# A change to a kernel

A Trainium2 kernel in raw Bass. Each change is traced through the code before it is run; then its result is given, and at the end why.

## The inputs

From the reference program:

~~~python
kernel_name = 'mk_gnn_preln_d2_gnn_r64_73597c'
_drawn_inputs = setup_inputs
def setup_inputs(seed: int=0):
    np.random.seed(seed)
    _w = jnp.asarray
    def _rec_inputs():
        import jax
        import jax.numpy as jnp
        _gk = jax.random.key(seed)
        x = -0.000202 + 1 * jax.random.normal(jax.random.fold_in(_gk, 1), (100000, 128), jnp.float32)
        src = jax.random.randint(jax.random.fold_in(_gk, 2), (50000,), 0, 100000, jnp.int32)
        dst = jax.random.randint(jax.random.fold_in(_gk, 3), (50000,), 0, 100000, jnp.int32)
        _o = jnp.argsort(dst, stable=True)
        src = src[_o]
        dst = dst[_o]
        edge_type_200 = jax.random.randint(jax.random.fold_in(_gk, 13), (50000,), 0, 200, jnp.int32)
        return (x, src, dst, edge_type_200)
    x, src, dst, edge_type_200 = _rec_inputs()
    def _L0_gnn_setup():
        import jax, jax.numpy as jnp
        import numpy as np
        N = 50000
        E = 500000
        R = 200
        DIN = 128
        DREL = 128
        DOUT = 128
        SLOPE = 0.01
        key = jax.random.key(seed)
        ks = jax.random.split(key, 6)
        x = jax.random.normal(ks[0], (N, DIN), dtype=jnp.float32)
        relation_embedding = jax.random.normal(ks[1], (R, DREL), dtype=jnp.float32)
        edge_index = jax.random.randint(ks[2], (2, E), 0, N, dtype=jnp.int32)
        edge_type = jax.random.randint(ks[3], (E,), 0, R, dtype=jnp.int32)
        W1 = jax.random.normal(ks[4], (2 * DIN + DREL, DOUT), dtype=jnp.float32) * 0.05
        b1 = jnp.zeros((DOUT,), dtype=jnp.float32)
        w2 = jax.random.normal(ks[5], (DOUT,), dtype=jnp.float32) * 0.05
        return {'x': x, 'relation_embedding': relation_embedding, 'W1': W1, 'b1': b1, 'w2': w2, 'edge_index': edge_index, 'edge_type': edge_type}
    _L0_gnn_all = _L0_gnn_setup()
    _L0_gnn_in = {k: v for k, v in _L0_gnn_all.items() if k in ('relation_embedding', 'W1', 'b1', 'w2')}
    del _L0_gnn_all
    def _L1_gnn_setup():
        import jax, jax.numpy as jnp
        import numpy as np
        N_NODES = 100000
        N_EDGES = 25000
        D_FEAT = 128
        key = jax.random.key(seed)
        k1, k2, k3 = jax.random.split(key, 3)
        feats = jax.random.normal(k1, (N_NODES, D_FEAT), dtype=jnp.float32)
        src = jax.random.randint(k2, (N_EDGES,), 0, N_NODES, dtype=jnp.int64)
        dst = jax.random.randint(k3, (N_EDGES,), 0, N_NODES, dtype=jnp.int64)
        return {'feats': feats, 'src': src, 'dst': dst}
    _L1_gnn_all = _L1_gnn_setup()
    _L1_gnn_in = {k: v for k, v in _L1_gnn_all.items() if k in ()}
    del _L1_gnn_all
    return {'x': x, 'src': src, 'dst': dst, 'edge_type_200': edge_type_200, 'L0_gnn_relation_embedding': _L0_gnn_in['relation_embedding'], 'L0_gnn_W1': _L0_gnn_in['W1'], 'L0_gnn_b1': _L0_gnn_in['b1'], 'L0_gnn_w2': _L0_gnn_in['w2']}
def setup_inputs(seed=0):
    import zlib
    import numpy as np
    out = dict(_drawn_inputs(seed))
    spreads = {'L0_gnn_b1': (0.0, 0.1)}
    factors = {'L0_gnn_w2': 6.054}
    for name, (base, spread) in spreads.items():
        noise = np.random.default_rng([zlib.crc32(name.encode()), seed]).standard_normal(out[name].shape)
        drawn = base * np.exp(spread * noise) if base else spread * noise
        out[name] = jnp.asarray(drawn.astype(out[name].dtype))
    for name, factor in factors.items():
        out[name] = (out[name] * factor).astype(out[name].dtype)
    return out
~~~

## The kernel

This version passes the check below. Parts that the changes do not touch are left out, as marked.

~~~python
import concourse.bass as bass
from concourse import mybir
from contextlib import ExitStack
P = 128
D = 128
GS = 16
BG = 4
NBLK = GS // BG
EPS = 1e-5
SLOPE = 0.01
FAR = float(2.0 ** 100)
SKIP = float(2 ** 20)
OFF = 200.0
def wait(engine, semaphore, value):
    if isinstance(value, int) and value <= 0:
        return
    engine.wait_ge(semaphore, value)
class At:
    def __init__(self, i, k):
# ... lines 20 to 25 stand in the diff
        self.n = 0
    def mark(self, instruction):
        self.n += 1
        instruction.then_inc(self.semaphore, 1)
    def settle(self):
        self.engine.wait_ge(self.semaphore, self.done + self.n)
    def then(self, instruction):
        self.mark(instruction)
        self.settle()
def gnn_two_layers(nc, x, src_e, dst_e, typ_e, rel, w1, b1, w2, out):
    f32, bf16, i32, u32 = mybir.dt.float32, mybir.dt.bfloat16, mybir.dt.int32, mybir.dt.uint32
    ALU, ACT, AX = mybir.AluOpType, mybir.ActivationFunctionType, mybir.AxisListType.X
# ... lines 38 to 40 left out
    RB = R - P
    NSB = -(-N // (GS * P))
    NG = NSB * GS
    NK = -(-NG // P)
    LOOPS = (NSB - 1) // 4
    assert NSB == 4 * LOOPS + 1 and EC % 4 == 0
    TAIL = N - (NSB - 1) * GS * P
    TG, TR = TAIL // P, TAIL % P
# ... lines 49 to 55 left out
    with ctx:
        def sb(name, shape, dt):
            return ctx.enter_context(nc.sbuf_tensor(name, shape, dt))
        def pb(name, shape, dt):
            return ctx.enter_context(nc.psum_tensor(name, shape, dt))
        def sem(name):
            return ctx.enter_context(nc.semaphore(name))
        ident = sb("ident", [P, P], f32)
        row = sb("row", [P, P], f32)
# ... lines 65 to 70 left out
        ones = sb("ones", [P, 1], f32)
# ... lines 72 to 83 left out
        has_t = sb("has_t", [P, NG], f32)
        xn = sb("xn", [P, 4, GS, D], f32)
        xe = sb("xe", [P, 2, GS, D], f32)
        an = sb("an", [P, 2, BG, D], f32)
        ae = sb("ae", [P, 2, BG, D], f32)
        heT = sb("heT", [P, 2, BG * P], f32)
        hnT = sb("hnT", [P, 2, GS * P], f32)
        cs = sb("cs", [P, 2, GS, D + 1], f32)
        sel = sb("sel", [P, 2, BG, P], f32)
# ... lines 93 to 96 left out
        selT = sb("selT", [P, 2, GS * P], bf16)
        scn = sb("scn", [GS, 2, 4, P], f32)
        plc = sb("plc", [P, 2, GS], f32)
        idx = sb("idx", [P, 4, GS], u32)
        qc = sb("qc", [P, 2, BG * D], f32)
        lr = sb("lr", [P, 2, BG * D], f32)
        st = sb("st", [P, 2 * GS, 6], f32)
        tiny = sb("tiny", [P, 12, 2 * GS], f32)
# ... lines 105 to 118 stand in the diff
        y_p = pb("y_p", [P, 2, BG * D], f32)
# ... lines 120 to 126 stand in the diff
        k_dve = sem("k_dve")
        k_pe = sem("k_pe")
        k_start = sem("k_start")
        k_startl = sem("k_startl")
        k_gat = [sem(f"k_gat{i}") for i in range(2)]
        k_free = sem("k_free")
        k_idx = sem("k_idx")
        k_tr = sem("k_tr")
        k_out = [sem(f"k_out{i}") for i in range(2)]
        k_rows = sem("k_rows")
        with ExitStack() as ctx1:
# ... lines 138 to 156 left out
            first = lr[:, 0, 0:NK].bitcast(i32)
# ... lines 158 to 169 left out
            def _(sp):
# ... lines 171 to 188 left out
            def _(pool):
# ... lines 190 to 208 left out
                for a in range(4):
                    steps.then(g.affine_select(out=fold[:, :], in_=fold[:, :], compare_op=ALU.not_equal, fill=1.0,
                                               base=-32 * a, pattern=[[-1, 32]], channel_multiplier=1))
# ... lines 212 to 220 left out
            def _(pe):
# ... lines 222 to 225 left out
                for c in range(4):
                    pe.wait_ge(k_idx, c + 1)
                    for j in range(CH // 4 + (CH % 4 > 0)):
                        w = min(4, CH - 4 * j)
                        last = nc.tensor.matmul(hist_p[0:32 * w, 0:32 * w],
# ... lines 231 to 248 left out
            def _(dve):
# ... lines 250 to 291 left out
                for k in range(NK):
                    i = k % 2
                    dve.wait_ge(k_gat[i], 48 * (k // 2 + 1))
                    wait(dve, k_out[i], 48 * (k // 2))
# ... lines 296 to 306 left out
                    v.tensor_scalar(m[:, 0:2, :], m[:, 2:4, :], 1.0, FAR, ALU.subtract, ALU.mult)
                    v.tensor_tensor(idf[i], idf[i], srf[i], ALU.add).then_inc(k_rows, 1)
                    dve.wait_ge(k_pe, k + 2)
                    v.tensor_copy(idx_t[:, k * P:(k + 1) * P], c_p[:, i, 0:P])
                    v.tensor_copy(plc_t[:, k * P:(k + 1) * P], c_p[:, i, P:2 * P]).then_inc(k_free, 1)
                dve.wait_ge(k_free, NK)
                for i in range(2):
                    dve.wait_ge(k_out[i], 48 * ((NK + 1 - i) // 2))
                v.memset(xe[:, :, :, :], 0.0)
                v.memset(rows[:, :, :], 0.0)
# ... lines 317 to 342 stand in the diff
                half = GS // 2
                return [(a[bass.ds(t.n * GS * P + h * half * P, half * P), :].rearrange("(g p) d -> p g d", p=P),
                         h * half, (h + 1) * half, P) for h in range(2)]
            at = (NSB - 1) * GS * P
            parts = []
            if TG:
                half = TG // 2
                for g0, g1 in ((0, half), (half, TG)):
                    parts.append((a[at + g0 * P:at + g1 * P, :].rearrange("(g p) d -> p g d", p=P), g0, g1, P))
# ... lines 352 to 356 left out
        def _(sp):
            def done(L, n):
                if L is L1:
                    wait(sp, L1.x1, n)
                elif not (isinstance(n, int) and n <= 0):
                    sp.wait_ge(L2.yfree, 2 + NBLK * n)
            def load_x(L, a, t, tail=False):
                wait(sp, L.stored[t.slot4], 32 * t.round4)
                first, second, *rest = nodes_of(a, t, tail)
                for r_rows, r0, r1, r_np in rest:
                    sp.dma_start(xn[0:r_np, t.slot4, r0:r1, :], r_rows).then_inc(L.rest_in, 16)
                    sp.wait_ge(L.rest_in, 16)
                for rows_, g0, g1, np_ in (first, second):
                    sp.dma_start(xn[0:np_, t.slot4, g0:g1, :], rows_).then_inc(L.x_in[t.slot4], 16)
            def load_idx(L, t):
                wait(sp, L.gathered[t.slot2], 256 * (t.round2 - 1))
                sp.dma_start(idx[:, t.slot4, :], idx_t[:, bass.ds(t.n * GS, GS)]).then_inc(L.idx_in[t.slot4], 16)
            def load_rows(L, n, t):
                done(L, t.n - 1)
                sp.sem_inc(L.row_turns, 1)
                sp.dma_start(plc[:, t.slot2, :], plc_t[:, bass.ds(t.n * GS, GS)]).then_inc(L.rows_in[t.slot2], 16)
# ... lines 378 to 388 left out
            def layer(L, n, a, to):
# ... lines 390 to 394 left out
                def turn(i, k, last=False):
                    store(L, to, At(i, k))
                    if not last or k < 2:
                        load_x(L, a, At(i, k + 3), tail=last and k == 1)
                        load_idx(L, At(i, k + 3))
                    if not last or k < 3:
                        load_rows(L, n, At(i, k + 2))
# ... lines 402 to 409 left out
                for s in range(4):
                    sp.wait_ge(L.stored[s], 32 * LOOPS + (16 * NTAIL if s == 0 else 0))
            sp.wait_ge(k_free, NK + 1)
            layer(L1, 1, x, x1_d)
            layer(L2, 2, x1_d, out)
        @block.gpsimd
        def _(pool):
            def gather(L, a, t):
                wait(pool, L.idx_in[t.slot4], 16 * (t.round4 + 1))
                wait(pool, L.ae, NBLK * (t.n - 1))
                pool.sem_inc(L.turns, 1)
                for j in range(GS):
                    nc.gpsimd.indirect_dma_start(out=xe[:, t.slot2, j, :], out_offset=None, in_=a,
                                                 in_offset=bass.IndirectOffsetOnAxis(ap=idx[:, t.slot4, j:j + 1], axis=0),
# ... lines 424 to 460 stand in the diff
                steps.then(v.tensor_tensor(m2, st[:, :, 2], st[:, :, 5], ALU.add))
# ... lines 462 to 659 stand in the diff
            def messages(t, q):
                L = L1
                pe.wait_ge(L.he, NBLK * t.n + q + 1)
                pe.wait_ge(L.oh, t.n + 1)
                wait(pe, L.cs, NBLK * t.n + q)
                for j in range(BG):
                    s = slice((q * BG + j) * P, (q * BG + j + 1) * P)
                    to = c_p[:, j // 2, (j % 2) * (D + 1):(j % 2 + 1) * (D + 1)]
                    mm(to, heT[:, q % 2, j * P:(j + 1) * P], w1a[:, :], start=True, stop=False)
                    for part in range(3):
                        mm(to, ota[:, t.slot2, s], rel3[:, 0, part, :], start=False, stop=False)
                    for part in range(3):
                        last = mm(to, otb[0:RB, t.slot2, s], rel3[0:RB, 1, part, :], start=False, stop=part == 2)
                last.then_inc(L.c, 1)
            def aggregate1(m, q):
                L = L1
                pe.wait_ge(L.sel, NBLK * m.n + q + 1)
                pe.wait_ge(L.yfree, NBLK * m.n + q + 1)
                for j in range(BG):
# ... lines 679 to 688 stand in the diff
                tr(bT_p, sc[:, 2, :], ident[:, :]).then_inc(L1.bT, 1)
# ... lines 690 to 698 stand in the diff
                    last = mm(sn_p[:, g:g + 1], hnT[:, t.slot2, g * P:(g + 1) * P], ub[:, :], start=True, stop=True)
                last.then_inc(L.sn, 1)
            def destination_scores(t):
                L = L1
                pe.wait_ge(L.sn3, t.n + 1)
                wait(pe, L.b, t.n)
# ... lines 705 to 763 stand in the diff
    from concourse.bass_utils import run_bass_kernel_spmd
    nc = bacc.Bacc("TRN2", target_bir_lowering=False, num_devices=1)
    n_edges, n_nodes = src.shape[0], x.shape[0]
    width = -(-(n_edges + P) // (4 * P)) * 4 * P
    def padded(a, end):
        return np.concatenate([a, np.full(width - n_edges, end, a.dtype)]).reshape(1, width)
    arrays = {"x": np.ascontiguousarray(x), "src": padded(src, 0), "dst": padded(dst, 2 * n_nodes),
# ... lines 771 to 777 left out
~~~

## The check

Each version is built for the chip and then run in the instruction-level simulator with its race detector on. The run must end, and the outputs must be finite and agree with the reference within bounds. A version can fail by a data race, a semaphore race, a deadlock, NaN or inf, wrong values, a read of memory that it has not written, or a refusal by the build. The simulator fills memory that was never written with NaN and refuses most reads of bytes that still belong to an earlier tile.

## Change 1, to the kernel above

~~~diff
--- before.py
+++ after.py
@@ -20,6 +20,52 @@
         self.n = 4 * i + k
         self.slot4, self.round4 = k % 4, i + k // 4
         self.slot2, self.round2 = k % 2, 2 * i + k // 2
+class Semaphores:
+    def __init__(self, sem, n):
+        def several(name, count):
+            return [sem(f"{name}{s}_{n}") for s in range(count)]
+        self.x_in = several("x_in", 4)
+        self.rest_in = sem(f"rest_in_{n}")
+        self.idx_in = several("idx_in", 4)
+        self.rows_in = several("rows_in", 2)
+        self.gathered = several("gathered", 2)
+        self.stored = several("stored", 4)
+        self.turns = sem(f"turns_{n}")
+        self.row_turns = sem(f"row_turns_{n}")
+        self.var = sem(f"var_{n}")
+        self.ln = sem(f"ln_{n}")
+        self.rstd0 = sem(f"rstd0_{n}")
+        self.rstd = sem(f"rstd_{n}")
+        self.ae = sem(f"ae_{n}")
+        self.an = sem(f"an_{n}")
+        self.sel = sem(f"sel_{n}")
+        self.y = sem(f"y_{n}")
+        self.yfree = sem(f"yfree_{n}")
+        self.x1 = sem(f"x1_{n}")
+        self.first = sem(f"first_{n}")
+        self.second = sem(f"second_{n}")
+        if n == 2:
+            return
+        self.tn = sem("tn")
+        self.te = sem("te")
+        self.hn = sem("hn")
+        self.he = sem("he")
+        self.oh = sem("oh")
+        self.c = sem("c")
+        self.cs = sem("cs")
+        self.sn = sem("sn")
+        self.split = sem("split")
+        self.sn3 = sem("sn3")
+        self.sd = sem("sd")
+        self.b = sem("b")
+        self.bT = sem("bT")
+        self.d = sem("d")
+        self.w = sem("w")
+        self.al = sem("al")
+        self.alT = sem("alT")
+        self.qc = sem("qc")
+        self.has_turns = sem("has_turns")
+        self.has = sem("has")
 class Steps:
     def __init__(self, engine, semaphore, done):
         self.engine, self.semaphore, self.done = engine, semaphore, done
@@ -105,14 +151,17 @@
         rstd0 = sb("rstd0", [P, 2 * GS], f32)
         lnv = sb("lnv", [P, 2 * GS], f32)
         var = sb("var", [P, 2 * GS], f32)
-        rstd = sb("rstd", [P, 2 * GS], f32)
-        nbias = sb("nbias", [P, 2 * GS], f32)
+        rstd = sb("rstd", [P, 2, 2 * GS], f32)
+        nbias = sb("nbias", [P, 2, 2 * GS], f32)
         sn3 = sb("sn3", [P, GS, 3], bf16)
         snr = sb("snr", [P, 2, GS], f32)
         sc = sb("sc", [P, 3, GS], f32)
         rows = sb("rows", [P, 8, P], f32)
         alpha = sb("alpha", [P, 2, GS], f32)
-        has = sb("has", [P, GS], f32)
+        half = sb("half", [P, GS, 64], bf16)[:, :, :]
+        quarter = sb("quarter", [P, GS, 32], bf16)[:, :, :]
+        some = sb("some", [P, 2, GS, 16], bf16)
+        has = sb("has", [P, 2, GS], f32)
         tn_p = pb("tn_p", [P, BG * P], f32)
         te_p = pb("te_p", [P, 2, BG * P], f32)
         c_p = pb("c_p", [P, 2, 512], f32)
@@ -120,7 +169,6 @@
         s_p = pb("s_p", [P, 512], f32)
         sn_p, sd_p = s_p[:, 0:GS], s_p[:, GS:4 * GS]
         bT_p, alT_p = s_p[0:GS, 64:64 + P], s_p[:, 192:192 + GS]
-        has_p = s_p[:, 256:256 + 16 * NBLK].rearrange("p (q c) -> p q c", c=16)
         k_in = sem("k_in")
         k_const = sem("k_const")
         k_pool = sem("k_pool")
@@ -317,26 +365,7 @@
                 for i in range(4):
                     last = v.memset(xn[:, i, :, :], 0.0)
                 last.then_inc(k_free, 1)
-        class Layer:
-            pass
-        layers = []
-        for n in (1, 2):
-            y = Layer()
-            for name in ("var", "rstd0", "rstd", "an", "ae", "tn", "te", "hn", "he", "oh", "c", "cs", "sn", "sn3", "sd",
-                         "b", "bT", "d", "w", "al", "alT", "sel", "y", "qc", "yfree", "x1", "act", "first", "second", "split", "hasr"):
-                if n == 1 or name in ("var", "rstd0", "rstd", "ae", "an", "sel", "y", "yfree", "x1", "act", "first", "second"):
-                    y.__dict__[name] = sem(f"{name}_{n}")
-            y.turns = sem(f"turns_{n}")
-            y.row_turns = sem(f"row_turns_{n}")
-            y.rest_in = sem(f"rest_in_{n}")
-            y.x_in = [sem(f"x_in{s}_{n}") for s in range(4)]
-            y.idx_in = [sem(f"idx_in{s}_{n}") for s in range(4)]
-            y.rows_in = [sem(f"rows_in{s}_{n}") for s in range(2)]
-            y.gathered = [sem(f"gathered{s}_{n}") for s in range(2)]
-            y.stored = [sem(f"stored{s}_{n}") for s in range(4)]
-            layers.append(y)
-        L1, L2 = layers
-        NROWS = {1: 4, 2: 1}
+        L1, L2 = Semaphores(sem, 1), Semaphores(sem, 2)
         block = ctx.enter_context(nc.Block())
         def nodes_of(a, t, tail):
             if not tail:
@@ -424,37 +453,69 @@
                                                  bounds_check=last_row, oob_is_err=False).then_inc(L.gathered[t.slot2], 16)
             pool.wait_ge(k_free, NK + 1)
             last_row = nc.gpsimd.to_reg(N - 1)
+            def nodes_with_edges(t):
+                pool.wait_ge(L1.oh, t.n + 1)
+                wait(pool, L1.x1, t.n - 1)
+                pool.sem_inc(L1.has_turns, 1)
+                marks = selT[:, t.slot2, :].rearrange("p (g s) -> p g s", s=P)
+                for level, to in enumerate((half, quarter, some[:, t.slot2, :, :])):
+                    n = to.shape[2]
+                    nc.gpsimd.tensor_tensor(to, marks[:, :, 0:n], marks[:, :, n:2 * n], ALU.max).then_inc(L1.has, 1)
+                    pool.wait_ge(L1.has, 3 * t.n + level + 1)
+                    marks = to
             for L, a in ((L1, x), (L2, x1_d)):
                 if L is L2:
                     for s in range(4):
                         pool.wait_ge(L1.stored[s], 32 * LOOPS + (16 * NTAIL if s == 0 else 0))
                 for k in range(5):
                     gather(L, a, At(0, k))
+                    if L is L1 and k >= 2:
+                        nodes_with_edges(At(0, k - 2))
                 with nc.gpsimd.Fori(1, LOOPS) as i:
                     for k in range(1, 5):
                         gather(L, a, At(i, k))
+                        if L is L1:
+                            nodes_with_edges(At(i, k - 2))
+                if L is L1:
+                    nodes_with_edges(At(LOOPS, -1))
+                    nodes_with_edges(At(LOOPS, 0))
         h2 = hnT[:, :, :].rearrange("p s (g d) -> p s g d", g=GS)
         own = cs[:, :, :, 0:D]
-        def run(engine_fori, first, second):
-            first(At(0, 0), None)
-            for k in range(1, 5):
-                first(At(0, k), At(0, k - 1))
+        def run(engine_fori, turn):
+            turn(At(0, 0), None, None)
+            for k in range(4):
+                turn(At(0, k + 1), At(0, k), At(0, k - 1) if k else None)
             with engine_fori(1, LOOPS) as i:
-                for k in range(1, 5):
-                    first(At(i, k), At(i, k - 1))
-            second(At(LOOPS, 0))
+                for k in range(4):
+                    turn(At(i, k + 1), At(i, k), At(i, k - 1))
+            turn(None, At(LOOPS, 0), At(LOOPS, -1))
+            turn(None, None, At(LOOPS, 0))
         @block.vector
         def _(dve):
             v = nc.vector
-            def stats(L, n, t, k_first):
-                steps = Steps(dve, L.first, k_first * t.n)
-                dve.wait_ge(L.x_in[t.slot4], 32 * (t.round4 + 1))
-                for j in range(GS):
-                    v.bn_stats(st[:, GS + j, :], xn[:, t.slot4, j, :])
-                dve.wait_ge(L.gathered[t.slot2], 256 * (t.round2 + 1))
-                for j in range(GS):
-                    last = v.bn_stats(st[:, j, :], xe[:, t.slot2, j, :])
-                steps.then(last)
+            SOFT = 9
+            K_FIRST = {1: 6, 2: 7}
+            K_SECOND = SOFT + NBLK
+            def stats_some(L, t, part):
+                if t is None:
+                    return
+                if part == 0:
+                    dve.wait_ge(L.x_in[t.slot4], 32 * (t.round4 + 1))
+                if part == 4:
+                    dve.wait_ge(L.gathered[t.slot2], 256 * (t.round2 + 1))
+                for j in range(part % 4 * BG, part % 4 * BG + BG):
+                    if part < 4:
+                        v.bn_stats(st[:, GS + j, :], xn[:, t.slot4, j, :])
+                    else:
+                        last = v.bn_stats(st[:, j, :], xe[:, t.slot2, j, :])
+                if part == 7:
+                    last.then_inc(L.first, 1)
+            def variances(L, n, t):
+                if t is None:
+                    return
+                steps = Steps(dve, L.first, K_FIRST[n] * t.n)
+                steps.n = 1
+                steps.settle()
                 msum, dm, m2, dm2, m2e = (tiny[:, c, :] for c in range(5))
                 v.tensor_tensor(msum, st[:, :, 1], st[:, :, 4], ALU.add)
                 v.tensor_tensor(dm, st[:, :, 1], st[:, :, 4], ALU.subtract)
@@ -462,198 +523,241 @@
                 v.scalar_tensor_tensor(dm2, dm, 0.25, dm, ALU.mult, ALU.mult)
                 steps.then(v.tensor_scalar(m2e, m2, 1.0 / D, EPS, ALU.mult, ALU.add))
                 v.tensor_tensor(var[:, :], dm2, m2e, ALU.add).then_inc(L.var, 1)
+            def factors(L, n, t):
+                if t is None:
+                    return
+                steps = Steps(dve, L.first, K_FIRST[n] * t.n)
+                steps.n = 3
                 dve.wait_ge(L.rstd0, t.n + 1)
-                t0, t1 = tiny[:, 5, :], tiny[:, 6, :]
+                msum, t0, t1 = tiny[:, 0, :], tiny[:, 5, :], tiny[:, 6, :]
+                r = rstd[:, t.slot2, :]
                 steps.then(v.tensor_tensor(t0, var[:, :], rstd0[:, :], ALU.mult))
                 steps.then(v.scalar_tensor_tensor(t1, t0, -0.5, rstd0[:, :], ALU.mult, ALU.mult))
-                wait(dve, L.ae, NBLK * t.n)
+                wait(dve, L.ae, NBLK * (t.n - 1))
+                wait(dve, L.an, NBLK * (t.n - 1))
                 if n == 2:
-                    wait(dve, L.an, NBLK * t.n)
                     v.tensor_scalar(tiny[:, 7, 0:GS], has_t[:, bass.ds(t.n * GS, GS)], -1.0, 1.0, ALU.mult, ALU.add)
-                steps.then(v.scalar_tensor_tensor(rstd[:, :], t1, 1.5, rstd0[:, :], ALU.add, ALU.mult))
+                steps.then(v.scalar_tensor_tensor(r, t1, 1.5, rstd0[:, :], ALU.add, ALU.mult))
                 if n == 2:
-                    steps.then(v.tensor_tensor(rstd[:, GS:2 * GS], rstd[:, GS:2 * GS], tiny[:, 7, 0:GS], ALU.mult))
-                v.scalar_tensor_tensor(nbias[:, :], msum, -0.5, rstd[:, :], ALU.mult, ALU.mult).then_inc(L.rstd, 1)
-                assert steps.n == k_first, steps.n
-            def first1(t, m):
+                    steps.then(v.tensor_tensor(r[:, GS:2 * GS], r[:, GS:2 * GS], tiny[:, 7, 0:GS], ALU.mult))
+                v.scalar_tensor_tensor(nbias[:, t.slot2, :], msum, -0.5, r, ALU.mult, ALU.mult).then_inc(L.rstd, 1)
+                assert steps.n == K_FIRST[n], steps.n
+            def one_hots(t):
+                if t is None:
+                    return
                 L = L1
-                stats(L, 1, t, 6)
-                dve.wait_ge(L.rstd, t.n + 1)
-                for q in range(NBLK):
-                    wait(dve, L.tn, NBLK * t.n + q - 1)
-                    for j in range(BG):
-                        g = q * BG + j
-                        last = v.tensor_scalar(an[:, q % 2, j, :], xn[:, t.slot4, g, :], rstd[:, GS + g:GS + g + 1],
-                                               nbias[:, GS + g:GS + g + 1], ALU.mult, ALU.add)
-                    last.then_inc(L.an, 1)
                 dve.wait_ge(L.rows_in[t.slot2], 64 * (t.round2 + 1))
                 wait(dve, L.sd, t.n - 1)
+                wait(dve, L.c, NBLK * (t.n - 1))
+                wait(dve, L.has, 3 * (t.n - 1))
                 v.tensor_scalar(ota[:, t.slot2, :], tyr[:, t.slot2, :], col[:, 0:1], None, ALU.is_equal)
                 v.tensor_scalar(otb[:, t.slot2, :], tyr[:, t.slot2, :], col[:, 1:2], None, ALU.is_equal)
                 v.tensor_scalar(selT[:, t.slot2, :], plr[:, t.slot2, :], col[:, 0:1], None, ALU.is_equal).then_inc(L.oh, 1)
-                if m is not None:
-                    second1(m)
-                steps = Steps(dve, L.split, 3 * t.n)
-                dve.wait_ge(L.sn, t.n + 1)
+            def split_scores(t):
+                if t is None:
+                    return
+                steps = Steps(dve, L1.split, 3 * t.n)
+                dve.wait_ge(L1.sn, t.n + 1)
                 steps.then(v.tensor_copy(sn3[:, :, 0], sn_p))
                 steps.then(v.tensor_tensor(snr[:, 0, :], sn_p, sn3[:, :, 0], ALU.subtract))
                 steps.then(v.tensor_copy(sn3[:, :, 1], snr[:, 0, :]))
-                v.tensor_tensor(sn3[:, :, 2], snr[:, 0, :], sn3[:, :, 1], ALU.subtract).then_inc(L.sn3, 1)
-            SOFT = 8
-            K_SECOND = SOFT + NBLK
-            def second1(m):
+                v.tensor_tensor(sn3[:, :, 2], snr[:, 0, :], sn3[:, :, 1], ALU.subtract).then_inc(L1.sn3, 1)
+            mF, mB, d, w, sF, sB, rc, al = (rows[0:GS, c, :] for c in range(8))
+            def scores(m, steps):
                 L = L1
-                steps = Steps(dve, L.second, K_SECOND * m.n)
                 sd, b0, b = sc[:, 0, :], sc[:, 1, :], sc[:, 2, :]
                 dve.wait_ge(L.sd, m.n + 1)
                 dve.wait_ge(L.cs, NBLK * (m.n + 1))
                 steps.then(v.tensor_reduce(sd, sd_p.rearrange("p (g a) -> p g a", a=3), AX, ALU.add))
                 steps.then(v.tensor_tensor(b0, sd, cs[:, m.slot2, :, D], ALU.add))
                 v.scalar_tensor_tensor(b, b0, SLOPE, b0, ALU.mult, ALU.max).then_inc(L.b, 1)
-                dve.wait_ge(L.bT, m.n + 1)
-                mF, mB, d, w, sF, sB, rc, al = (rows[0:GS, c, :] for c in range(8))
+            def maxima(m, steps):
+                dve.wait_ge(L1.bT, m.n + 1)
                 reset = scn[:, m.slot2, :, :]
                 steps.then(v.tensor_tensor_scan(mF, reset[:, 0, :], bT_p, -FAR, ALU.add, ALU.max))
                 steps.then(v.tensor_tensor_scan(mB[:, ::-1], reset[:, 1, ::-1], mF[:, ::-1], -FAR, ALU.add, ALU.max))
-                v.tensor_tensor(d, bT_p, mB, ALU.subtract).then_inc(L.d, 1)
-                dve.wait_ge(L.w, m.n + 1)
+                v.tensor_tensor(d, bT_p, mB, ALU.subtract).then_inc(L1.d, 1)
+            def weights(m, steps):
+                dve.wait_ge(L1.w, m.n + 1)
+                reset = scn[:, m.slot2, :, :]
                 steps.then(v.tensor_tensor_scan(sF, reset[:, 2, :], w, 0.0, ALU.mult, ALU.add))
                 steps.then(v.tensor_tensor_scan(sB[:, ::-1], reset[:, 3, ::-1], sF[:, ::-1], 0.0, ALU.mult, ALU.max))
                 steps.then(v.reciprocal(rc, sB))
-                v.tensor_tensor(al, w, rc, ALU.mult).then_inc(L.al, 1)
+                v.tensor_tensor(al, w, rc, ALU.mult).then_inc(L1.al, 1)
+            def select(L, m, q):
+                if q >= 2:
+                    dve.wait_ge(L.y, NBLK * m.n + q - 1)
+                for j in range(BG):
+                    g = q * BG + j
+                    if L is L1:
+                        last = v.tensor_scalar(sel[:, q % 2, j, :], row[:, :], plc[:, m.slot2, g:g + 1],
+                                               alpha[:, 0, g:g + 1], ALU.is_equal, ALU.mult)
+                    else:
+                        last = v.tensor_scalar(sel[:, q % 2, j, :], row[:, :], plc[:, m.slot2, g:g + 1], None,
+                                               ALU.is_equal)
+                last.then_inc(L.sel, 1)
+            def add1(m, f, steps):
+                L, g0 = L1, f * BG
+                dve.wait_ge(L.qc, NBLK * m.n + f + 1)
+                if f >= 2:
+                    dve.wait_ge(L.second, steps.done + SOFT + f - 1)
+                v.tensor_tensor(lr[:, f % 2, :], y_p[:, f % 2, :], qc[:, f % 2, :], ALU.max).then_inc(L.yfree, 1)
+                dve.wait_ge(L.yfree, 2 + NBLK * m.n + f + 1)
+                for j in range(BG):
+                    xs = xn[:, m.slot4, g0 + j, :]
+                    last = v.scalar_tensor_tensor(xs, lr[:, f % 2, j * D:(j + 1) * D], has[:, m.slot2, g0 + j:g0 + j + 1], xs,
+                                                  ALU.mult, ALU.add)
+                if f < NBLK - 1:
+                    steps.mark(last)
+                else:
+                    last.then_inc(L.x1, 1)
+                    steps.mark(v.tensor_copy(has_t[:, bass.ds(m.n * GS, GS)], has[:, m.slot2, :]))
+            def turn1(n, t, m):
+                L = L1
+                if m is None:
+                    for part in range(8):
+                        stats_some(L, n, part)
+                    variances(L, 1, n)
+                    factors(L, 1, n)
+                    one_hots(n)
+                    split_scores(t)
+                    return
+                steps = Steps(dve, L.second, K_SECOND * m.n)
+                stats_some(L, n, 0)
+                scores(m, steps)
+                stats_some(L, n, 1)
+                maxima(m, steps)
+                stats_some(L, n, 2)
+                weights(m, steps)
+                stats_some(L, n, 3)
                 dve.wait_ge(L.alT, m.n + 1)
                 steps.then(v.tensor_copy(alpha[:, 0, :], alT_p))
-                for q in range(NBLK + 1):
-                    if q < NBLK:
-                        if q >= 2:
-                            dve.wait_ge(L.y, NBLK * m.n + q - 1)
-                        for j in range(BG):
-                            g = q * BG + j
-                            last = v.tensor_scalar(sel[:, q % 2, j, :], row[:, :], plc[:, m.slot2, g:g + 1],
-                                                   alpha[:, 0, g:g + 1], ALU.is_equal, ALU.mult)
-                        last.then_inc(L.sel, 1)
+                select(L, m, 0)
+                select(L, m, 1)
+                stats_some(L, n, 4)
+                dve.wait_ge(L.has, 3 * (m.n + 1))
+                steps.then(v.tensor_reduce(has[:, m.slot2, :], some[:, m.slot2, :, :], AX, ALU.max))
+                stats_some(L, n, 5)
+                add1(m, 0, steps)
+                select(L, m, 2)
+                stats_some(L, n, 6)
+                add1(m, 1, steps)
+                select(L, m, 3)
+                stats_some(L, n, 7)
+                variances(L, 1, n)
+                add1(m, 2, steps)
+                split_scores(t)
+                factors(L, 1, n)
+                add1(m, 3, steps)
+                assert steps.n == K_SECOND, steps.n
+                one_hots(n)
+            def own_row(m, q):
+                dve.wait_ge(L2.an, NBLK * m.n + q + 1)
+                xs = xn[:, m.slot4, q * BG:(q + 1) * BG, :]
+                v.tensor_tensor(xs, xs, own[:, m.slot2, q * BG:(q + 1) * BG, :], ALU.add).then_inc(L2.second, 1)
+            def add2(m, f):
+                dve.wait_ge(L2.second, NBLK * m.n + f + 1)
+                dve.wait_ge(L2.y, NBLK * m.n + f + 1)
+                xs = xn[:, m.slot4, f * BG:(f + 1) * BG, :].rearrange("p a b -> p (a b)")
+                v.tensor_tensor(xs, xs, y_p[:, f % 2, :], ALU.add).then_inc(L2.yfree, 1)
+            def turn2(n, t, m):
+                L = L2
+                if m is None:
+                    for part in range(8):
+                        stats_some(L, n, part)
+                    variances(L, 2, n)
+                    factors(L, 2, n)
+                    return
+                dve.wait_ge(L.rows_in[m.slot2], 16 * (m.round2 + 1))
+                select(L, m, 0)
+                select(L, m, 1)
+                for q in range(NBLK):
+                    own_row(m, q)
+                    stats_some(L, n, 2 * q)
+                    if q >= 2:
+                        select(L, m, q)
                     if q > 0:
-                        f, g0 = q - 1, (q - 1) * BG
-                        dve.wait_ge(L.y, NBLK * m.n + f + 1)
-                        v.tensor_scalar(has[:, g0:g0 + BG], has_p[:, f, 0:BG], 0.5, None, ALU.is_gt).then_inc(L.hasr, 1)
-                        dve.wait_ge(L.qc, NBLK * m.n + f + 1)
-                        if f >= 2:
-                            dve.wait_ge(L.second, steps.done + SOFT + f - 1)
-                        v.tensor_tensor(lr[:, f % 2, :], y_p[:, f % 2, :], qc[:, f % 2, :], ALU.max).then_inc(L.yfree, 1)
-                        dve.wait_ge(L.yfree, 2 + NBLK * m.n + f + 1)
-                        for j in range(BG):
-                            xs = xn[:, m.slot4, g0 + j, :]
-                            last = v.scalar_tensor_tensor(xs, lr[:, f % 2, j * D:(j + 1) * D], has[:, g0 + j:g0 + j + 1], xs,
-                                                          ALU.mult, ALU.add)
-                        if f < NBLK - 1:
-                            steps.mark(last)
-                last.then_inc(L.x1, 1)
-                steps.mark(v.tensor_copy(has_t[:, bass.ds(m.n * GS, GS)], has[:, :]))
-                assert steps.n == K_SECOND, steps.n
-            def first2(t, m):
-                stats(L2, 2, t, 7)
-                if m is not None:
-                    second2(m)
-            def second2(m):
-                L = L2
-                dve.wait_ge(L.rows_in[m.slot2], 16 * (m.round2 + 1))
-                for q in range(NBLK + 1):
-                    if q < NBLK:
-                        if q >= 2:
-                            dve.wait_ge(L.y, NBLK * m.n + q - 1)
-                        for j in range(BG):
-                            g = q * BG + j
-                            last = v.tensor_scalar(sel[:, q % 2, j, :], row[:, :], plc[:, m.slot2, g:g + 1], None,
-                                                   ALU.is_equal)
-                        last.then_inc(L.sel, 1)
-                        dve.wait_ge(L.an, NBLK * m.n + q + 1)
-                        xs = xn[:, m.slot4, q * BG:(q + 1) * BG, :]
-                        v.tensor_tensor(xs, xs, own[:, m.slot2, q * BG:(q + 1) * BG, :], ALU.add).then_inc(L.second, 1)
-                    if q > 0:
-                        f = q - 1
-                        dve.wait_ge(L.second, NBLK * m.n + f + 1)
-                        dve.wait_ge(L.y, NBLK * m.n + f + 1)
-                        xs = xn[:, m.slot4, f * BG:(f + 1) * BG, :].rearrange("p a b -> p (a b)")
-                        v.tensor_tensor(xs, xs, y_p[:, f % 2, :], ALU.add).then_inc(L.yfree, 1)
+                        add2(m, q - 1)
+                    stats_some(L, n, 2 * q + 1)
+                variances(L, 2, n)
+                add2(m, NBLK - 1)
+                factors(L, 2, n)
             dve.wait_ge(k_free, NK + 1)
             v.memset(alpha[:, 1, 0:1], 0.0).then_inc(L1.yfree, 2)
             v.memset(alpha[:, 1, 1:2], 0.0).then_inc(L2.yfree, 2)
-            run(v.Fori, first1, second1)
+            run(v.Fori, turn1)
             dve.wait_ge(L1.second, K_SECOND * NSB)
-            run(v.Fori, first2, second2)
+            run(v.Fori, turn2)
         @block.scalar
         def _(act):
             a = nc.scalar.activation
-            def rstds(L, t):
-                dve_done = t.n + 1
-                act.wait_ge(L.var, dve_done)
-                a(lnv[:, :], var[:, :], ACT.Ln).then_inc(L.act, 1)
-                act.wait_ge(L.act, t.n + 1)
+            def inverse_roots(L, t):
+                if t is None:
+                    return
+                act.wait_ge(L.var, t.n + 1)
+                a(lnv[:, :], var[:, :], ACT.Ln).then_inc(L.ln, 1)
+                act.wait_ge(L.ln, t.n + 1)
                 a(rstd0[:, :], lnv[:, :], ACT.Exp, scale=-0.5).then_inc(L.rstd0, 1)
-                act.wait_ge(L.rstd, t.n + 1)
-            def first1(t, m):
+            def norm(L, t, q, function, to, rows_, base, signal):
+                for j in range(BG):
+                    g = q * BG + j
+                    last = a(to[:, j, :], rows_[:, g, :], function, bias=nbias[:, t.slot2, base + g:base + g + 1],
+                             scale=rstd[:, t.slot2, base + g:base + g + 1])
+                last.then_inc(signal, 1)
+            def exponentials(m):
+                act.wait_ge(L1.d, m.n + 1)
+                a(rows[0:GS, 3, :], rows[0:GS, 2, :], ACT.Exp).then_inc(L1.w, 1)
+            def messages_out(t, q):
+                act.wait_ge(L1.c, NBLK * t.n + q + 1)
+                if q == 0:
+                    wait(act, L1.y, NBLK * (t.n - 1))
+                a(cs[:, t.slot2, q * BG:(q + 1) * BG, :].rearrange("p (a b) c -> p a (b c)", a=2),
+                  c_p[:, :, 0:2 * (D + 1)], ACT.Copy).then_inc(L1.cs, 1)
+            def slopes(m, q):
+                act.wait_ge(L1.y, NBLK * m.n + q + 1)
+                act.wait_ge(L1.yfree, NBLK * m.n + q + 1)
+                a(qc[:, q % 2, :], y_p[:, q % 2, :], ACT.Copy, scale=SLOPE).then_inc(L1.qc, 1)
+            def turn1(n, t, m):
                 L = L1
-                rstds(L, t)
-                for q in range(NBLK + 1):
-                    if q < NBLK:
+                if t is not None:
+                    act.wait_ge(L.rstd, t.n + 1)
+                for q in range(NBLK):
+                    if t is not None:
+                        wait(act, L.tn, NBLK * t.n + q - 1)
+                        norm(L, t, q, ACT.Identity, an[:, q % 2, :, :], xn[:, t.slot4, :, :], GS, L.an)
+                    if q == 0 and m is not None:
+                        exponentials(m)
+                    if t is not None:
                         wait(act, L.te, NBLK * t.n + q - 1)
-                        for j in range(BG):
-                            g = q * BG + j
-                            last = a(ae[:, q % 2, j, :], xe[:, t.slot2, g, :], ACT.Identity, bias=nbias[:, g:g + 1],
-                                     scale=rstd[:, g:g + 1])
-                        last.then_inc(L.ae, 1)
+                        norm(L, t, q, ACT.Identity, ae[:, q % 2, :, :], xe[:, t.slot2, :, :], 0, L.ae)
                         act.wait_ge(L.tn, NBLK * t.n + q + 1)
                         wait(act, L.y, NBLK * (t.n - 1))
                         a(hnT[:, t.slot2, q * BG * P:(q + 1) * BG * P], tn_p[:, :], ACT.Relu).then_inc(L.hn, 1)
-                    if q == NBLK:
-                        messages_out(t, 0)
-                    if q > 0:
-                        e = q - 1
-                        act.wait_ge(L.te, NBLK * t.n + e + 1)
-                        wait(act, L.c, NBLK * t.n + e - 1)
-                        a(heT[:, e % 2, :], te_p[:, e % 2, :], ACT.Relu).then_inc(L.he, 1)
-                    if q == 2 and m is not None:
-                        exps1(m)
-                for q in range(NBLK):
-                    if q < NBLK - 1:
-                        messages_out(t, q + 1)
-                    if m is not None:
-                        slopes1(m, q)
-            def messages_out(t, q):
-                act.wait_ge(L1.c, NBLK * t.n + q + 1)
-                a(cs[:, t.slot2, q * BG:(q + 1) * BG, :].rearrange("p (a b) c -> p a (b c)", a=2),
-                  c_p[:, :, 0:2 * (D + 1)], ACT.Copy).then_inc(L1.cs, 1)
-            def exps1(m):
-                act.wait_ge(L1.d, m.n + 1)
-                a(rows[0:GS, 3, :], rows[0:GS, 2, :], ACT.Exp).then_inc(L1.w, 1)
-            def slopes1(m, q):
-                act.wait_ge(L1.y, NBLK * m.n + q + 1)
-                wait(act, L1.yfree, NBLK * m.n + q + 1)
-                a(qc[:, q % 2, :], y_p[:, q % 2, :], ACT.Copy, scale=SLOPE).then_inc(L1.qc, 1)
-            def second1(m):
-                exps1(m)
-                for q in range(NBLK):
-                    slopes1(m, q)
-            def first2(t, m):
+                        if q > 0:
+                            messages_out(t, q - 1)
+                        act.wait_ge(L.te, NBLK * t.n + q + 1)
+                        wait(act, L.c, NBLK * t.n + q - 1)
+                        a(heT[:, q % 2, :], te_p[:, q % 2, :], ACT.Relu).then_inc(L.he, 1)
+                    if q > 0 and m is not None:
+                        slopes(m, q - 1)
+                if t is not None:
+                    messages_out(t, NBLK - 1)
+                inverse_roots(L, n)
+                if m is not None:
+                    slopes(m, NBLK - 1)
+            def turn2(n, t, m):
                 L = L2
-                rstds(L, t)
-                wait(act, L.y, NBLK * (t.n - 1))
-                wait(act, L.second, NBLK * (t.n - 1))
-                for q in range(NBLK):
-                    for j in range(BG):
-                        g = q * BG + j
-                        last = a(h2[:, t.slot2, g, :], xe[:, t.slot2, g, :], ACT.Relu, bias=nbias[:, g:g + 1],
-                                 scale=rstd[:, g:g + 1])
-                    last.then_inc(L.ae, 1)
-                for q in range(NBLK):
-                    for j in range(BG):
-                        g = q * BG + j
-                        last = a(own[:, t.slot2, g, :], xn[:, t.slot4, g, :], ACT.Relu, bias=nbias[:, GS + g:GS + g + 1],
-                                 scale=rstd[:, GS + g:GS + g + 1])
-                    last.then_inc(L.an, 1)
+                if t is not None:
+                    act.wait_ge(L.rstd, t.n + 1)
+                    wait(act, L.y, NBLK * (t.n - 1))
+                    wait(act, L.second, NBLK * (t.n - 1))
+                    for q in range(NBLK):
+                        norm(L, t, q, ACT.Relu, own[:, t.slot2, q * BG:(q + 1) * BG, :], xn[:, t.slot4, :, :], GS, L.an)
+                        norm(L, t, q, ACT.Relu, h2[:, t.slot2, q * BG:(q + 1) * BG, :], xe[:, t.slot2, :, :], 0, L.ae)
+                inverse_roots(L, n)
             nc.scalar.preload_act_table_set("natural_log_exp_and_others")
-            run(nc.scalar.Fori, first1, second1)
-            run(nc.scalar.Fori, first2, lambda m: None)
+            run(nc.scalar.Fori, turn1)
+            run(nc.scalar.Fori, turn2)
         @block.tensor
         def _(pe):
             mm, tr = nc.tensor.matmul, nc.tensor.transpose
@@ -679,10 +783,7 @@
                     g = q * BG + j
                     to = y_p[:, q % 2, j * D:(j + 1) * D]
                     mm(to, hnT[:, m.slot2, g * P:(g + 1) * P], w1s[:, 1, :], start=True, stop=False)
-                    mm(to, sel[:, q % 2, j, :], cs[:, m.slot2, g, 0:D], start=False, stop=True)
-                wait(pe, L.hasr, NBLK * m.n + q)
-                for j in range(BG):
-                    last = mm(has_p[:, q, j:j + 1], sel[:, q % 2, j, :], ones[:, :], start=True, stop=True)
+                    last = mm(to, sel[:, q % 2, j, :], cs[:, m.slot2, g, 0:D], start=False, stop=True)
                 last.then_inc(L.y, 1)
             def scores_to_rows(m):
                 pe.wait_ge(L1.b, m.n + 1)
@@ -690,9 +791,8 @@
             def weights_to_columns(m):
                 pe.wait_ge(L1.al, m.n + 1)
                 mm(alT_p, rows[:, 7, :], ident[:, 0:GS], start=True, stop=True).then_inc(L1.alT, 1)
-            def node_scores(t, has_read):
+            def node_scores(t):
                 L = L1
-                wait(pe, L.hasr, has_read)
                 pe.wait_ge(L.hn, NBLK * (t.n + 1))
                 wait(pe, L.sn3, t.n)
                 for g in range(GS):
@@ -705,59 +805,53 @@
                 for g in range(GS):
                     last = mm(sd_p[:, 3 * g:3 * g + 3], selT[:, t.slot2, g * P:(g + 1) * P], sn3[:, g, :], start=True, stop=True)
                 last.then_inc(L.sd, 1)
-            def first1(t, m):
-                L = L1
-                for q in range(NBLK):
-                    pe.wait_ge(L.an, NBLK * t.n + q + 1)
-                    wait(pe, L.hn, NBLK * t.n + q)
-                    for j in range(BG):
-                        last = tr(tn_p[:, j * P:(j + 1) * P], an[:, q % 2, j, :], ident[:, :])
-                    last.then_inc(L.tn, 1)
-                    pe.wait_ge(L.ae, NBLK * t.n + q + 1)
-                    wait(pe, L.he, NBLK * t.n + q - 1)
-                    for j in range(BG):
-                        last = tr(te_p[:, q % 2, j * P:(j + 1) * P], ae[:, q % 2, j, :], ident[:, :])
-                    last.then_inc(L.te, 1)
-                    if q == 2:
-                        messages(t, 0)
-                        if m is not None:
-                            scores_to_rows(m)
-                    if q == 3:
-                        messages(t, 1)
+            def nodes_turned(t, q):
+                pe.wait_ge(L1.an, NBLK * t.n + q + 1)
+                wait(pe, L1.hn, NBLK * t.n + q)
+                for j in range(BG):
+                    last = tr(tn_p[:, j * P:(j + 1) * P], an[:, q % 2, j, :], ident[:, :])
+                last.then_inc(L1.tn, 1)
+            def edges_turned(t, q):
+                pe.wait_ge(L1.ae, NBLK * t.n + q + 1)
+                wait(pe, L1.he, NBLK * t.n + q - 1)
+                for j in range(BG):
+                    last = tr(te_p[:, q % 2, j * P:(j + 1) * P], ae[:, q % 2, j, :], ident[:, :])
+                last.then_inc(L1.te, 1)
+            def turn1(n, t, m):
+                if m is not None:
+                    scores_to_rows(m)
+                if t is not None:
+                    nodes_turned(t, 0)
+                    edges_turned(t, 0)
                 if m is not None:
                     weights_to_columns(m)
-                    messages(t, 2)
-                    aggregate1(m, 0)
-                    messages(t, 3)
-                    aggregate1(m, 1)
-                    node_scores(t, NBLK * m.n + 2)
-                    aggregate1(m, 2)
-                    aggregate1(m, 3)
-                else:
-                    messages(t, 2)
-                    messages(t, 3)
-                    node_scores(t, 0)
-                destination_scores(t)
-            def second1(m):
-                scores_to_rows(m)
-                weights_to_columns(m)
                 for q in range(NBLK):
-                    aggregate1(m, q)
-            def first2(t, m):
-                if m is not None:
-                    second2(m)
-            def second2(m):
+                    if t is not None:
+                        if q < NBLK - 1:
+                            nodes_turned(t, q + 1)
+                        messages(t, q)
+                        if q < NBLK - 1:
+                            edges_turned(t, q + 1)
+                        else:
+                            node_scores(t)
+                    if m is not None:
+                        aggregate1(m, q)
+                if t is not None:
+                    destination_scores(t)
+            def turn2(n, t, m):
                 L = L2
-                pe.wait_ge(L.ae, NBLK * (m.n + 1))
+                if m is None:
+                    return
                 for q in range(NBLK):
+                    pe.wait_ge(L.ae, NBLK * m.n + q + 1)
                     pe.wait_ge(L.sel, NBLK * m.n + q + 1)
                     pe.wait_ge(L.yfree, NBLK * m.n + q + 1)
                     for j in range(BG):
                         last = mm(y_p[:, q % 2, j * D:(j + 1) * D], sel[:, q % 2, j, :], h2[:, m.slot2, q * BG + j, :],
                                   start=True, stop=True)
                     last.then_inc(L.y, 1)
-            run(nc.tensor.Fori, first1, second1)
-            run(nc.tensor.Fori, first2, second2)
+            run(nc.tensor.Fori, turn1)
+            run(nc.tensor.Fori, turn2)
 def kernel(x, src, dst, edge_type_200, L0_gnn_relation_embedding, L0_gnn_W1, L0_gnn_b1, L0_gnn_w2):
     import numpy as np
     import concourse.bacc as bacc
~~~

### Trace

1. The hunks in order.
 - `Semaphores` replaces the `Layer` dictionary. `act` becomes `ln`; `hasr` goes; `has`, `has_turns` are new; `NROWS` goes.
 - `rstd`, `nbias` and `has` get two slots; `half`, `quarter`, `some` are new; `has_p` leaves the `s_p` bank.
 - GpSimd gains `nodes_with_edges`, three max steps over `selT`.
 - `run` becomes a pipeline of three blocks: n (statistics), t (transposes, messages), m (softmax, aggregation).
 - Vector code is cut into pieces and interleaved; the layer-1 `an` norm moves to ScalarE; `SOFT` is 9.
 - ScalarE and TensorE turns are reordered; the `has_p` matmuls and their two `hasr` waits go.

2. Loop ranges. With 100000 nodes, NSB is 49 and LOOPS is 12. The prologue gives (0,-,-), (1,0,-), (2,1,0), (3,2,1), (4,3,2). Loop i=1, k=0 gives (5,4,3); i=11, k=3 gives (48,47,46); then (-,48,47) and (-,-,48). GpSimd covers nodes 0 to 2 in the prologue, then 3 to 46, then 47 and 48. `At(12,-1)` has n=47, slot2=1, round2=23. Every block is visited once by every engine.

3. Is the new `has` the same quantity? Formerly it was the sum of alpha over a node's edges, tested above 0.5. `selT` is `plr == col`, node on the partition, edge on the free axis; `destination_scores` contracts it over nodes, which agrees. The maxima shrink 128 to 64, 32 and 16; the Vector reduce finishes with 0 or 1. bf16 holds both exactly. The operands are SBUF only, so the Trainium skill's ban on GpSimd touching PSUM is not met.

4. Who protects `half`, `quarter`, `some` and `selT`? Each level waits `L1.has, 3 * t.n + level + 1`, so its output has landed before the next level or block. `some` slot t was last read for block t-2; `wait(pool, L1.x1, t.n - 1)` needs x1(t-2), which follows that settled reduce. `selT` is rewritten after `wait(dve, L.has, 3 * (t.n - 1))`, so the maxima of block t-2 are finished; the `sd` and `c` waits cover the TensorE readers of the one-hots.

5. Could GpSimd block the ring? It runs gather(2), nodes(0), gather(3). gather(3) needs idx(3), loaded after store(0), which needs x1(0) in Vector turn 2. That turn needs gathered(2) and `has` at 3, both earlier on GpSimd. The steady order gather(n), nodes(n-2) matches: nodes(n-2) needs oh(n-2) from turn n-2. Row loads fit too: `one_hots(n)` stands after `add1(m, 3)`, so the load released by x1(n-2) can arrive.

6. The layer-1 cycle among TensorE, ScalarE and Vector, turn (n,t,m). TensorE sends bT first, so Vector gives d, ScalarE gives w before ae0, and Vector gives al for `weights_to_columns`. At q=0 TensorE needs an(1) for `nodes_turned`; ScalarE reaches it after he0, which needs only te(0). `messages(t,0)` needs he0, present. ScalarE q=1 then takes c(0) and slopes(m,0), whose y TensorE produces before it asks for an(2). At q=2, aggregate 2 needs yfree 4m+3, add1(m,0), which needs qc 1 and `has`; both are available.

7. The turn's end. TensorE q=3: messages(3) needs he 4 and cs 3; ScalarE issues both before slopes(m,2). `node_scores` then sends sn before aggregate 3. ScalarE takes c 4, then `inverse_roots(n)` on var, issued by Vector before add1(2). Vector takes qc 3, sn, rstd0, and finally qc 4. aggregate 3 needs add1(m,1), already passed. No ring closes on itself.

8. The shared `s_p` bank after the `hasr` waits go. The skill says two engines in one bank and quadrant collide even at different columns. sd reads settle before b, and bT is written after b. bT reads precede d; w and al follow, and alT is written after al. The alpha copy settles before `select(m,0)`, and TensorE passed aggregate(m,0) before `node_scores`. `split_scores` settles its sn reads before sn3, which `destination_scores` awaits. With `has_p` gone, neither removed wait has anything left to guard.

9. Other PSUM banks. y_p bank q%2 is rewritten after yfree of q-2; Vector reads it after qc, so after ScalarE's read. c_p is rewritten after cs; te_p after he; tn_p after hn. Each c_p accumulation group ends before the next start flag in that bank, and no second group is open there.

10. Do the step counters agree? variances sets 1, then 2 and 3; factors goes 4, 5, 6, and 7 in layer 2, matching `K_FIRST`. The second counter: 2 scores, 2 maxima, 3 weights, 1 alpha, 1 reduce make 9; four marks make 13. For f=2 the wait is SOFT+1=10, the first add, which frees `lr` slot 0; f=3 waits 11.

11. Slots of `rstd` and `nbias`. factors(n) waits ae and an at 4(n-1), so block n-2 is completely normalised. `rstd0` is rewritten after var(n), issued after the settled reads of factors(n-1). `hnT` and `cs` slot t wait y 4(t-1), covering block t-2. `sel` slots 0 and 1 are rewritten for m after qc of block m-1, hence after y.

12. Layer 2. own(t) waits second and y at 4(t-1); `own_row` waits an, `add2` waits second and y. TensorE waits ae per q, and ScalarE issues each pair in q order, so ae q+1 arrives. The first layer-2 writes to `cs` and `hnT` follow rstd(0), after `dve.wait_ge(L1.second, K_SECOND * NSB)`. `has_t` is complete there too.

13. Names and space. Growth is 2048+1024+1024+64+256+256 = 4672 bytes a partition; the total cannot be formed with lines left out. Uses of `NROWS` in omitted lines cannot be checked; printed lines have none. Local `half` in `nodes_of` shadows only inside that function.

14. The riskiest new access is GpSimd's read of `selT` beside Vector's next one-hot write; `wait(dve, L.has, 3 * (t.n - 1))` closes it. No fault survives in the printed lines, so a pass is forecast, with residual risk in space and the many reordered waits.

Verdict before the run: it passes the check (chance of passing: 80 in 100).

### Result

The version was refused by the build.

~~~text
AssertionError: tensor_tensor on nc.gpsimd: max with in0 dt.bfloat16, in1 dt.bfloat16 and out dt.bfloat16 has no Pool-engine datapath: with a floating-point out the Pool engine runs only pow, or add, subtract and mult on floating-point inputs (neuron-cc: NCC_IBIR766 "the Pool engine only supports pow/add/subtract/mult for float TensorTensor", or NCC_IXCG966 / NCC_IXCG083 when in0 is a 32- or 64-bit integer); use nc.vector.tensor_tensor
  line 869, in kernel: gnn_two_layers(nc, *args, out)
  line 444, in gnn_two_layers: @block.gpsimd
  line 473, in _: nodes_with_edges(At(0, k - 2))
  line 463, in nodes_with_edges: nc.gpsimd.tensor_tensor(to, marks[:, :, 0:n], marks[:, :, n:2 * n], ALU.max).then_inc(L1.has, 1)
~~~

## Trying a fix

The build refuses the first `nc.gpsimd.tensor_tensor` in `nodes_with_edges`: `max` with bf16 inputs and a bf16 out, where the Pool engine with a floating-point out runs only pow, or add, subtract and mult. The added line with `ALU.max` sets it off, for all three levels; no step of the trace checked the operation. A repair needs an allowed operation and still a `has` of 0 or 1. The entries of `selT` are 0 or 1, so three additions give at most 2, 4 and 8, exact in bf16. The Vector maximum over 16 sums is then 0 to 8, so it must be clamped at 1, with `SOFT` raised to 10 for the extra counted step. Moving the maxima to `nc.vector` would undo the offload. No other printed Pool instruction uses such a maximum.

~~~diff
--- before.py
+++ after.py
@@ -461,5 +461,5 @@
                 for level, to in enumerate((half, quarter, some[:, t.slot2, :, :])):
                     n = to.shape[2]
-                    nc.gpsimd.tensor_tensor(to, marks[:, :, 0:n], marks[:, :, n:2 * n], ALU.max).then_inc(L1.has, 1)
+                    nc.gpsimd.tensor_tensor(to, marks[:, :, 0:n], marks[:, :, n:2 * n], ALU.add).then_inc(L1.has, 1)
                     pool.wait_ge(L1.has, 3 * t.n + level + 1)
                     marks = to
@@ -494,5 +494,5 @@
         def _(dve):
             v = nc.vector
-            SOFT = 9
+            SOFT = 10
             K_FIRST = {1: 6, 2: 7}
             K_SECOND = SOFT + NBLK
@@ -638,4 +638,5 @@
                 dve.wait_ge(L.has, 3 * (m.n + 1))
                 steps.then(v.tensor_reduce(has[:, m.slot2, :], some[:, m.slot2, :, :], AX, ALU.max))
+                steps.then(v.tensor_scalar(has[:, m.slot2, :], has[:, m.slot2, :], 1.0, None, ALU.min))
                 stats_some(L, n, 5)
                 add1(m, 0, steps)
~~~

Addition of bf16 values is on the message's list, and the clamp makes `has` exactly 0 or 1 before `add1` and the copy to `has_t`. The clamp reads after the reduce has settled and settles itself. The count becomes 10 + 4 = 14, and the waits for f=2 and f=3 become 11 and 12, the first and second adds. The refusal came while GpSimd was being built, so space held up to there, but the reordered waits of the other engines remain untested. Chance of passing: 75 in 100.

The patched version passed the check.

The run confirms that addition in place of the maximum, the clamp and `SOFT = 10` together pass the check; neither the clamp nor the raised count was tested alone, and the patched version was not run on a chip. The patch removes the refused operation itself. It adds no wait on GpSimd and one settled Vector step a block.

## Why change 1 failed

The rule is the build's own: whether the Pool engine has a datapath for this instruction depends on the operation together with the dtypes, and a floating-point output narrows the choice. Before the change no GpSimd arithmetic was involved: a TensorE product of `sel` and `ones` gave the sum, and Vector's `ALU.is_gt` against 0.5 made the mark.

On a chip. The build refuses this version, so no program exists and nothing reaches a chip.

The trace in hindsight. Step 3 went wrong. It visited the right instruction, followed the widths 128 to 64, 32 and 16, and then closed legality with "The operands are SBUF only, so the Trainium skill's ban on GpSimd touching PSUM is not met." That checks memory, not the operation: it was assumed that GpSimd accepts `ALU.max` on bf16 as Vector does. The pieces were printed: `nc.gpsimd.tensor_tensor`, `ALU.max`, and `bf16` for `selT`, `half`, `quarter` and `some`. The operation list itself is the message's. The Trainium skill's GPSIMD page names max among the elementwise work that belongs on VectorE and gives speed as the reason; a remark on speed does not settle whether the build accepts the operation.

Step 14 then named the `selT` read beside the next one-hot write as the riskiest access, an ordering matter, while the new instruction's legality had not been settled; its "No fault survives in the printed lines" was therefore false. The recount in step 10 (9 and 13) holds for the failing version. Step 13's sum does not: `rstd` and `nbias` each go from 128 to 256 bytes a partition, so each grows by 128, and the total growth is 4416 bytes, not 4672. That slip has no part in the refusal.

To carry over. When a change puts a `tensor_tensor` on GpSimd, check the ALU operation together with the dtypes, not only that the operands lie in SBUF: by the build's message, a floating-point output allows only pow, or add, subtract and mult on floating-point inputs there.
